# A change to a kernel

A Trainium2 kernel in raw Bass. Each change is traced through the code before it is run; then its result is given, and at the end why.

## The inputs

The reference program's inputs, by name, type and shape:

~~~text
x: float32 [12500, 16]
src: int32 [400000]
dst: int32 [400000]
edge_attr_3: float32 [400000, 3]
edge_attr_48: float32 [400000, 48]
edge_attr_8: float32 [400000, 8]
node_vec1: float32 [12500, 1]
L0_gnn_W_msg_tp: float32 [16, 8, 16]
L0_gnn_W_msg_lin: float32 [16, 16]
L0_gnn_W_upd_tp: float32 [16, 16, 16]
L0_gnn_W_upd_lin: float32 [16, 16]
L1_gnn_eps1: float32 []
L1_gnn_w1a: float32 [16, 16]
L1_gnn_b1a: float32 [16]
L1_gnn_w1b: float32 [16, 16]
L1_gnn_b1b: float32 [16]
L1_gnn_eps2: float32 []
L1_gnn_w2a: float32 [16, 16]
L1_gnn_b2a: float32 [16]
L1_gnn_w2b: float32 [16, 16]
L1_gnn_b2b: float32 [16]
L2_gnn_W: float32 [16, 16]
L2_gnn_b: float32 [16]
L3_gnn_fc0_w1: float32 [48, 48]
L3_gnn_fc0_b1: float32 [48]
L3_gnn_fc0_w2: float32 [48, 320]
L3_gnn_fc0_b2: float32 [320]
L3_gnn_fc1_w1: float32 [48, 48]
L3_gnn_fc1_b1: float32 [48]
L3_gnn_fc1_w2: float32 [48, 320]
L3_gnn_fc1_b2: float32 [320]
L3_gnn_bn0_gs: float32 [16]
L3_gnn_bn0_bs: float32 [16]
L3_gnn_bn0_gv: float32 [4]
L3_gnn_bn1_gs: float32 [16]
L3_gnn_bn1_bs: float32 [16]
~~~

## The kernel

This version passes the check below. Parts that the changes do not touch are left out, as marked.

~~~python
from contextlib import ExitStack
import concourse.bass as bass
import numpy as np
from concourse import mybir
ALU = mybir.AluOpType
ACT = mybir.ActivationFunctionType
AX = mybir.AxisListType
F32 = mybir.dt.float32
BF16 = mybir.dt.bfloat16
I32 = mybir.dt.int32
FP8 = mybir.dt.float8e4
P = 128
N_NODES = 12500
N_EDGES = 400000
F = 16
DE = 8
DH = 48
NV = 4
VF = 3 * NV
HS, HD = 8, 4
LOG_S, LOG_D = 10, 9
NGS = -(-N_NODES // (HS * P))
NGD = -(-N_NODES // (HD * P))
NB = NGS * NGD
NBLK = NGS * HS
NW = NBLK * F
EPP = N_EDGES // P
# ... lines 28 to 35 stand in the diff
NGR = NT // SB
NTURN = NGR // U
NCHUNK = -(-NT // P)
BANK = 512
LEAD = 24
HW = DH + 1
# ... lines 42 to 45 left out
ROW = 140
L_SRC, L_DST, L_CNT, L_VEC, L_PAIR = range(5)
# ... lines 48 to 50 left out
WS, WD = HS * F, HD * F
# ... lines 52 to 54 left out
WPAIR = HD * F2
Q = 125
QJ = EPP // Q
PB = 8
NIT = P // PB
CONSTS = {}
def build_constants():
# ... lines 62 to 71 left out
    at = 0
# ... lines 73 to 83 left out
class Kernel:
    def __init__(self, nc, ctx, ins, out):
        self.nc, self.ins, self.out, self.ctx = nc, ins, out, ctx
        self.sems = []
        self.rows_d = nc.dram_tensor("edge_rows", (P * NT, ROW), F32, kind="Internal").ap()
        self.meta_d = nc.dram_tensor("edge_index", (P, NSUB * 5 * SUB), F32, kind="Internal").ap()
        self.unit_d = nc.dram_tensor("edge_unit", (P, EPP * 3), F32, kind="Internal").ap()
        self.vec_d = nc.dram_tensor("vector_messages", (P, NT * VF), F32, kind="Internal").ap()
# ... lines 92 to 94 left out
    def c(self, name):
        at, n = CONSTS[name]
        return self.consts[:, at:at + n]
    def sb(self, name, shape, dt=F32, ctx=None):
        return (ctx or self.ctx).enter_context(self.nc.sbuf_tensor(name, shape, dt))
    def ps(self, ctx, name, shape, dt=F32):
        return ctx.enter_context(self.nc.psum_tensor(name, shape, dt))
    def sem(self, name):
        self.sems.append(self.nc.alloc_semaphore(name=name))
# ... lines 104 to 109 left out
def load_constants(K):
    nc = K.nc
    loaded = K.sem("consts_loaded")
    with nc.Block() as block:
        @block.sync
        def _(sp):
            sp.dma_start(K.consts[:], K.ins["consts"]).then_inc(loaded, 16)
            sp.wait_ge(loaded, 16)
def count_edges(K, sort_ctx):
    nc = K.nc
    K.base = K.sb("base", [P, NB], F32, sort_ctx)
    K.end = K.sb("end", [P, NB], F32, sort_ctx)
    with ExitStack() as ctx:
        def sb(name, shape, dt=F32):
            return K.sb(name, shape, dt, ctx)
# ... lines 125 to 128 left out
        src_h, dst_h = sb("src_h", [Q, P, QJ], I32), sb("dst_h", [Q, P, QJ], I32)
        ohs = sb("ohs", [Q, 2, PB // 2, QJ, NGS], BF16)
        ohd = sb("ohd", [Q, 2, PB // 2, QJ, NGD], BF16)
        zeros = sb("zeros", [P, BANK], BF16)
        zerof = sb("zerof", [P, NB])
        ones = sb("ones", [P, P])
        hist = src_h[:].bitcast(F32).rearrange("q p j -> q (p j)")[0:NGD, 0:NGS * P].rearrange(
            "d (s i b w) -> d s i b w", s=NGS, b=4, w=2)
        cnt = sb("cnt", [P, NB])
# ... lines 138 to 144 stand in the diff
        square = meta[:, :, 0, :]
        hist_ps = K.ps(ctx, "hist_ps", [P, 4, BANK])
        cnt_ps = K.ps(ctx, "cnt_ps", [P, BANK])
        tot_ps = K.ps(ctx, "tot_ps", [P, BANK])
# ... lines 149 to 154 left out
        pad_ready, tail_filled, last_ready, last_filled = (K.sem("a_pad_ready"), K.sem("a_tail_filled"),
# ... lines 156 to 160 left out
        rows_v = K.rows_d.rearrange("(p t) c -> p (t c)", p=P)
        TAIL = N_EDGES // P
        block = ctx.enter_context(nc.Block())
        @block.sync
        def _(sp):
            for t, n in ((src_h, "src"), (dst_h, "dst")):
                sp.dma_start(t[:], K.ins[n].rearrange("(p q j) -> q p j", p=P, q=Q)).then_inc(hist_loaded, 16)
            for t, n in ((src_i, "src"), (dst_i, "dst")):
                sp.dma_start(t[:], K.ins[n].rearrange("(p t) -> p t", p=P)).then_inc(idx_loaded, 16)
            sp.dma_start(vec[:].rearrange("p t c -> p (t c)"),
# ... lines 171 to 178 stand in the diff
            sp.wait_ge(tail_filled, n * 16)
            sp.wait_ge(meta_ready, 1)
            sp.dma_start(K.meta_d, meta[:].rearrange("p q c k -> p (q c k)")).then_inc(meta_stored, 16)
            sp.wait_ge(last_ready, 1)
            with sp.Fori(0, NGD) as r:
                vals = nc.values_load_multi_w_load_instructions(
                    last[0:1, bass.ds(r * NGS, NGS)], engines=(mybir.EngineType.SP,), min_val=0, max_val=(NT - 1) * ROW,
# ... lines 186 to 194 stand in the diff
                body(h, h, True)
            with eng.Fori(1, NIT) as turn:
                for h in range(2):
                    body(turn * 2 + h, h, False)
        @block.vector
        def _(v):
            step = Chain(v, dve_step)
            v.memset(pad[:], 0.0).then_inc(pad_ready, 1)
# ... lines 203 to 209 left out
            def one_hot(n, h, first):
                if not first:
                    v.wait_ge(hist_used, n - 1)
                some = bass.ds(n * (PB // 2 * QJ), PB // 2 * QJ)
# ... lines 214 to 232 left out
            for b in range(4):
                ins = v.tensor_copy(hist[:, :, :, b, :].rearrange("d s i w -> d i w s"),
                                    hist_ps[0:NGD, b, 0:NIT * 2 * NGS].rearrange("d (i w s) -> d i w s", w=2, s=NGS))
            ins.then_inc(hist_taken, 1)
            v.wait_ge(turned, 1)
            v.tensor_copy(cnt[:], cnt_ps[:, 0:NB]).then_inc(cnt_taken, 1)
            v.wait_ge(summed, 1)
# ... lines 240 to 249 stand in the diff
            v.wait_ge(act_norm, 1)
            step(v.tensor_scalar(norm, norm, 1e-12, None, ALU.add))
            step(v.reciprocal(norm, norm))
# ... lines 253 to 260 left out
            def step(ins):
                ins.then_inc(pool_step, 1)
# ... lines 263 to 274 left out
        def _(pe):
# ... lines 276 to 278 left out
            def count(turn):
                for h in range(2):
                    pe.wait_ge(ohd_ready, turn * 2 + h + 1)
# ... lines 282 to 298 left out
            pe.matmul(pre_ps[:, 0:NB], K.c("before"), cnt[:], start=True, stop=True).then_inc(summed, 1)
def place_edges(K):
    nc = K.nc
    with ExitStack() as ctx:
        def sb(name, shape, dt=F32):
            return K.sb(name, shape, dt, ctx)
# ... lines 305 to 319 left out
        offs = sb("offs", [P, 2, P], I32)
# ... lines 321 to 324 left out
        loaded = [K.sem(f"b_loaded{s}") for s in range(SLOTS)]
# ... lines 326 to 328 left out
        place_step, placed, copied, measured, filled = (K.sem("b_place_step"), K.sem("b_placed"), K.sem("b_copied"),
# ... lines 330 to 341 left out
        def _(sp):
            def load(q, s, first, turn):
# ... lines 344 to 348 left out
                sp.dma_start(meta[:, s].rearrange("p c k -> p (c k)"),
                             K.meta_d[:, bass.ds(q * (5 * SUB), 5 * SUB)]).then_inc(loaded[s], 16)
                sp.dma_start(unit[:, s].rearrange("p k c -> p (k c)"),
                             K.unit_d[:, bass.ds(q * (3 * SUB), 3 * SUB)]).then_inc(loaded[s], 16)
                sp.dma_start(attr[:, s, :], K.ins["edge_attr_48"].rearrange("(p t) c -> p (t c)", p=P)[
                    :, bass.ds(q * (SUB * DH), SUB * DH)]).then_inc(loaded[s], 16)
                sp.dma_start(a8[:, s, :], K.ins["edge_attr_8"].rearrange("(p t) c -> p (t c)", p=P)[
                    :, bass.ds(q * (SUB * DE), SUB * DE)]).then_inc(loaded[s], 16)
            turns(sp, load)
            sp.wait_ge(offs_ready, 1)
            for n in range(NL):
                first = n % 3 * NCHUNK
# ... lines 361 to 426 left out
        def _(act):
            act.wait_ge(const_ready, 1)
            act.wait_ge(rows_ready, 1)
            def fill(q, s, first, turn):
                act.wait_ge(loaded[s], turn * 64 + 64)
# ... lines 432 to 437 left out
                nc.scalar.copy(rows[:, s, :, C_A8:C_A8 + DE], a8[:, s, :].rearrange("p (k c) -> p k c", c=DE)
                               ).then_inc(copied, 1)
# ... lines 440 to 447 left out
                act.wait_ge(copied, q + 1)
# ... lines 449 to 451 left out
                nc.scalar.activation(lows[:, s, :, 4 * C_LOS:4 * C_LOS + 2 * P], far[:].rearrange("p k s n -> p k (s n)"),
                                     ACT.Relu, scale=-1.0, bias=K.c("one"), saturate=False).then_inc(filled, 1)
            turns(act, fill)
        @block.gpsimd
        def _(pool):
            def landed(turn, b, wrapped):
                pool.wait_ge(scattered[b], (turn - 1 if wrapped else turn) * (16 * SUB) + 16 * SUB)
            def scatter(q, s, first, turn):
                pool.wait_ge(filled, q + 1)
                pool.sem_inc(pool_go, 1)
                pool.wait_ge(placed, q + 1)
                pool.sem_inc(pool_go, 1)
                for k in range(SUB):
                    pool.indirect_dma_start(K.rows_d, bass.IndirectOffsetOnAxis(place[:, s, k:k + 1], axis=0),
                                            rows[:, s, k, :], None).then_inc(scattered[s], 16)
                    if k == 5 and not (first and s == 0):
                        landed(turn, (s - 1) % SLOTS, s == 0)
                        pool.sem_inc(slot_free, 1)
# ... lines 470 to 472 left out
class Group:
    def __init__(self, turn, m):
        at = 0 if turn is None else turn
        self.n, self.use = at * U + m, at + m // U
        self.k = m % U
def run_groups(eng, stages):
    def at(turn, m):
        for lag, stage in stages:
            if turn is not None or 0 <= m - lag < NGR:
                stage(Group(turn, m - lag))
    for m in range(U):
        at(None, m)
    with eng.Fori(1, NTURN) as turn:
        for m in range(U):
            at(turn, m)
    for m in range(NGR, NGR + max(lag for lag, _ in stages)):
        at(None, m)
class Pass:
    def __init__(self, K, name, ctx):
        self.K, self.nc, self.name, self.ctx = K, K.nc, name, ctx
        self.lead = {}
    def sb(self, n, shape, dt=F32):
        return self.K.sb(f"{self.name}_{n}", shape, dt, self.ctx)
# ... lines 496 to 502 left out
    def done(self, eng, s, n):
        eng.wait_ge(s, n + LEAD)
MOST = {L_SRC: (NGS - 1) * WS, L_DST: (NGD - 1) * WD, L_PAIR: (NGD - 1) * WPAIR,
        L_CNT: (NGD - 1) // (BANK // WCNT) * BANK + (BANK // WCNT - 1) * WCNT,
        L_VEC: (NGS - 1) // (BANK // WVEC) * BANK + (BANK // WVEC - 1) * WVEC}
# ... lines 508 to 515 stand in the diff
    def load(self, sp, half, h, first):
# ... lines 517 to 538 stand in the diff
    for h in range(U // CH):
        O.load(sp, h, h, True)
    for k in range(U):
        rows_load(k, k, True)
    with sp.Fori(1, NTURN) as turn:
        for k in range(U):
            if k % CH == 0:
                O.load(sp, turn * (U // CH) + k // CH, k // CH, False)
# ... lines 547 to 552 left out
def copy_pass(K, name, table, acc_out, cnt_out=None):
# ... lines 554 to 556 left out
    PER = BANK // WIDE
    NBANK = -(-NGD // PER)
    C0 = C_OHS
    SLAG, OPG = 2, 2 if counts else 1
    R2, R3 = 2, 3
    with ExitStack() as ctx:
        W = Pass(K, name, ctx)
# ... lines 564 to 567 left out
        ohT = W.sb("ohT", [P, R2, SB * P])
        ohlo = W.sb("ohlo", [P, R3, SB, P])
        masked = W.sb("masked", [P, R2, 2, BANK])
        msg = W.sb("msg", [P, R3, SB, F])
        outer = W.sb("outer", [P, R3, SB, WIDE])
        acc = W.ps("acc", [P, NBANK * BANK])
        turn_ps = W.ps("turn", [P, 2, BANK])
        gps = W.ps("gps", [P, 2, BANK])
        loaded = [W.sem(f"loaded{k}") for k in range(U)]
        W.sp_go, W.pe_go, W.act_go, W.pool_go = (W.sem(f"{e}_go") for e in ("sp", "pe", "act", "pool"))
        ready, flushed = W.sem("ready"), W.sem("flushed")
        turned, copied, gathered, masks, messages = (W.sem("turned"), W.sem("copied"), W.sem("gathered"), W.sem("masks"),
                                                     W.sem("messages"))
        converted, outers, scattered = W.sem("converted"), W.sem("outers"), W.sem("scattered")
        O = Offsets(W, L_SRC, L_CNT if counts else L_DST, SLAG)
        start, done = W.start, W.done
        rows_v = K.rows_d.rearrange("(p t) c -> p t c", p=P)
        block = ctx.enter_context(nc.Block())
        @block.sync
        def _(sp):
            def load(n, k, first):
# ... lines 589 to 595 left out
                sp.dma_start(rows[:, k, :, :], rows_v[:, bass.ds(n * SB, SB), C0:ROW]).then_inc(loaded[k], 16)
            load_loop(W, sp, load, O)
        @block.tensor
        def _(pe):
# ... lines 600 to 602 left out
            def turn(G, h):
                if h == 0:
                    pe.wait_ge(loaded[G.k], G.use * 16 + 16)
                    pe.sem_inc(W.pe_go, 1)
                done(pe, copied, G.n * 2 + h - 1)
                pe.sem_inc(W.pe_go, 1)
                for t in range(4):
                    ins = pe.matmul(turn_ps[:, h, t * P:(t + 1) * P],
                                    lows[:, G.k, h * 4 + t, 4 * (C_LOS - C0):4 * (C_LOS - C0) + P], ident[:],
                                    start=True, stop=True)
                ins.then_inc(turned, 1)
            def gather(G, h):
                if h == 0:
                    O.fetch(pe, G)
                done(pe, copied, G.n * 2 + h + 1)
                done(pe, masks, G.n * 2 + h - 1)
                for t in range(4):
                    ins = pe.matmul(gps[:, h, t * WS:(t + 1) * WS], ohT[:, G.k % R2, (h * 4 + t) * P:(h * 4 + t + 1) * P],
                                    table[:, bass.ds(O.at["gather"][h * 4 + t], WS)], start=True, stop=True)
                ins.then_inc(gathered, 1)
            def scatter(G, h):
                late = isinstance(G.n, int) and G.n + SLAG >= NGR
                if h == 0:
                    if late:
                        O.fetch(pe, Group(None, G.n + SLAG))
                    done(pe, outers, (G.n + 1) * OPG)
                    done(pe, converted, G.n + 1)
                    pe.sem_inc(W.pe_go, 1)
                for t in range(h * 4, h * 4 + 4):
                    ins = pe.matmul(acc[:, bass.ds(O.at["scatter"][t], WIDE)], ohlo[:, G.k % R3, t, :], outer[:, G.k % R3, t, :],
                                    start=False, stop=False, skip_group_check=True)
                if h == 1:
                    ins.then_inc(scattered, 1)
# ... lines 636 to 638 left out
        def _(v):
# ... lines 640 to 642 left out
            def mask(G, h):
                done(v, gathered, G.n * 2 + h + 1)
                v.tensor_tensor(masked[:, G.k % R2, h, :].rearrange("p (t f b) -> p t f b", t=4, f=F),
                                gps[:, h, :].rearrange("p (t f b) -> p t f b", t=4, f=F),
                                rows[:, G.k, h * 4:h * 4 + 4, C_OHS - C0:C_OHS - C0 + HS].unsqueeze(2).to_broadcast(
                                    [P, 4, F, HS]), ALU.mult).then_inc(masks, 1)
            def fold(G):
                done(v, masks, G.n * 2 + 2)
                done(v, outers, (G.n - R3 + 1) * OPG)
                v.tensor_reduce(msg[:, G.k % R3, :, :],
                                masked[:, G.k % R2, :, :].rearrange("p h (t f b) -> p (h t) f b", t=4, f=F), AX.X, ALU.add
                                ).then_inc(messages, 1)
            run_groups(v, [(1, lambda G: mask(G, 0)), (1, lambda G: mask(G, 1)), (1, fold)])
            done(v, scattered, NGR)
            for b in range(NBANK):
                first, n = b * PER, min(PER, NGD - b * PER)
# ... lines 659 to 664 left out
        def _(act):
            start(act, copied, converted)
            def copy_turned(G, h):
                done(act, turned, G.n * 2 + h + 1)
                done(act, gathered, (G.n - R2) * 2 + h + 1)
                nc.scalar.copy(ohT[:, G.k % R2, h * BANK:(h + 1) * BANK], turn_ps[:, h, :]).then_inc(copied, 1)
            def convert(G):
# ... lines 672 to 691 left out
def first_pass(K, name, table, acc_out):
# ... lines 693 to 695 left out
    SLAG = 4
    R2, R3 = 2, 3
    with ExitStack() as ctx:
        W = Pass(K, name, ctx)
# ... lines 700 to 703 left out
        ohT = W.sb("ohT", [P, R2, SB * P])
        ohlo = W.sb("ohlo", [P, R3, SB, P])
        masked = W.sb("masked", [P, R2, BANK])
        xg = W.sb("xg", [P, R3, SB * F])
        xT = W.sb("xT", [P, R2, P])
        prod = W.sb("prod", [P, R2, SB, DE * F])
        tsum = W.sb("tsum", [P, R2, SB * F])
        msg = W.sb("msg", [P, R3, SB, F])
        outer = W.sb("outer", [P, R3, SB, WS])
        acc = W.ps("acc", [P, NBANK * BANK])
        turn_ps = W.ps("turn", [P, BANK])
        gps = W.ps("gps", [P, BANK])
        y_ps = W.ps("y", [P, 2, BANK])
        loaded = [W.sem(f"loaded{k}") for k in range(U)]
        W.sp_go, W.pe_go, W.act_go, W.pool_go = (W.sem(f"{e}_go") for e in ("sp", "pe", "act", "pool"))
        ready = W.sem("ready")
        turned, copied, gathered, masks, folded = (W.sem("turned"), W.sem("copied"), W.sem("gathered"), W.sem("masks"),
                                                   W.sem("folded"))
        x_turned, x_copied, multiplied, products, sums = (W.sem("x_turned"), W.sem("x_copied"), W.sem("multiplied"),
                                                          W.sem("products"), W.sem("sums"))
        messages, converted, outers, scattered = W.sem("messages"), W.sem("converted"), W.sem("outers"), W.sem("scattered")
        O = Offsets(W, L_DST, L_SRC, SLAG)
        start, done = W.start, W.done
        rows_v = K.rows_d.rearrange("(p t) c -> p t c", p=P)
# ... lines 728 to 741 left out
        def _(pe):
# ... lines 743 to 745 left out
            def turn(G, h):
                if h == 0:
                    pe.wait_ge(loaded[G.k], G.use * 16 + 16)
                    pe.sem_inc(W.pe_go, 1)
                done(pe, copied, G.n * 2 + h)
                pe.sem_inc(W.pe_go, 1)
                for t in range(4):
                    ins = pe.matmul(turn_ps[:, t * P:(t + 1) * P],
                                    lows[:, G.k, h * 4 + t, 4 * (C_LOD - C0):4 * (C_LOD - C0) + P], ident[:],
                                    start=True, stop=True)
                ins.then_inc(turned, 1)
            def gather(G):
                O.fetch(pe, G)
                done(pe, copied, G.n * 2 + 2)
                done(pe, masks, G.n)
                for t in range(SB):
                    ins = pe.matmul(gps[:, t * WD:(t + 1) * WD], ohT[:, G.k % R2, t * P:(t + 1) * P],
                                    table[:, bass.ds(O.at["gather"][t], WD)], start=True, stop=True)
                ins.then_inc(gathered, 1)
# ... lines 765 to 775 left out
            def scatter(G, h):
                if h == 0:
                    late = isinstance(G.n, int) and G.n + SLAG >= NGR
                    if late:
                        O.fetch(pe, Group(None, G.n + SLAG))
                    done(pe, outers, G.n + 1)
                    done(pe, converted, G.n + 1)
                    pe.sem_inc(W.pe_go, 1)
                for t in range(h * 4, h * 4 + 4):
                    ins = pe.matmul(acc[:, bass.ds(O.at["scatter"][t], WS)], ohlo[:, G.k % R3, t, :], outer[:, G.k % R3, t, :],
                                    start=False, stop=False, skip_group_check=True)
                if h == 1:
                    ins.then_inc(scattered, 1)
# ... lines 789 to 791 left out
        def _(v):
# ... lines 793 to 801 left out
            def total(G):
                done(v, products, G.n + 1)
                done(v, messages, G.n - R2 + 1)
                v.tensor_reduce(tsum[:, G.k % R2, :].rearrange("p (t f) -> p t f", f=F),
                                prod[:, G.k % R2, :, :].rearrange("p t (f j) -> p t f j", f=F), AX.X, ALU.add
                                ).then_inc(sums, 1)
            def mask(G):
                done(v, gathered, G.n + 1)
                v.tensor_tensor(masked[:, G.k % R2, :].rearrange("p (t f b) -> p t f b", t=SB, f=F),
                                gps[:].rearrange("p (t f b) -> p t f b", t=SB, f=F),
                                rows[:, G.k, :, C_OHD - C0:C_OHD - C0 + HD].unsqueeze(2).to_broadcast([P, SB, F, HD]), ALU.mult
                                ).then_inc(masks, 1)
            def fold(G):
                done(v, masks, G.n + 1)
                done(v, x_turned, G.n - R3 + 1)
                v.tensor_reduce(xg[:, G.k % R3, :].rearrange("p (t f) -> p t f", f=F),
                                masked[:, G.k % R2, :].rearrange("p (t f b) -> p t f b", t=SB, f=F), AX.X, ALU.add
                                ).then_inc(folded, 1)
# ... lines 820 to 823 left out
        def _(act):
            start(act, copied, x_copied, messages, converted)
            def copy_turned(G, h):
                done(act, turned, G.n * 2 + h + 1)
                done(act, gathered, G.n - R2 + 1)
                nc.scalar.copy(ohT[:, G.k % R2, h * BANK:(h + 1) * BANK], turn_ps[:]).then_inc(copied, 1)
            def copy_x(G):
                done(act, x_turned, G.n + 1)
                done(act, multiplied, G.n - R2 + 1)
                nc.scalar.copy(xT[:, G.k % R2, :], y_ps[:, 0, 0:P]).then_inc(x_copied, 1)
            def message(G):
                done(act, sums, G.n + 1)
                done(act, outers, G.n - R3 + 1)
                nc.scalar.activation(msg[:, G.k % R3, :, :].rearrange("p t f -> p (t f)"), tsum[:, G.k % R2, :], ACT.Silu,
                                     scale=float(1.0 / np.sqrt(F * DE))).then_inc(messages, 1)
            def convert(G):
# ... lines 840 to 846 left out
        def _(pool):
            start(pool, outers)
            def spread(G):
                done(pool, messages, G.n + 1)
                done(pool, scattered, G.n - R3 + 1)
                nc.gpsimd.tensor_tensor(outer[:, G.k % R3, :, :].rearrange("p t (a f) -> p t a f", f=F),
                                        rows[:, G.k, :, C_OHS - C0:C_OHS - C0 + HS].unsqueeze(3).to_broadcast([P, SB, HS, F]),
                                        msg[:, G.k % R3, :, :].unsqueeze(2).to_broadcast([P, SB, HS, F]), ALU.mult
                                        ).then_inc(outers, 1)
            run_groups(pool, [(3, spread)])
# ... lines 857 to 864 stand in the diff
    TG = SB // HG
    NQ, NJ = (F + NV, F) if second else (F, F + NV)
    WN = NQ * NJ
    LIST = L_PAIR if second else L_DST
    with ExitStack() as ctx:
        W = Pass(K, name, ctx)
        attrs = W.sb("attrs", [P, U, SB, AW])
        rows = W.sb("rows", [P, U, SB, ROW - AW])
        lows = rows[:].bitcast(FP8)
        ident = W.sb("ident", [P, P], BF16)
# ... lines 875 to 881 stand in the diff
        prod = W.sb("prod", [P, R2, SB, WN])
        msg = W.sb("msg", [P, R3, SB, NJ])
        outer = W.sb("outer", [P, R3, SB, WS])
        if second:
# ... lines 886 to 890 left out
        misc = W.ps("misc", [P, BANK])
        gps = W.ps("gps", [P, BANK])
        w_ps = W.ps("w", [P, 2, BANK])
        loaded = [W.sem(f"loaded{k}") for k in range(U)]
        W.sp_go, W.pe_go, W.act_go, W.pool_go = (W.sem(f"{e}_go") for e in ("sp", "pe", "act", "pool"))
        ready = W.sem("ready")
        turned, copied, a_turned, a_copied, hidden, h_copied = (
            W.sem("turned"), W.sem("copied"), W.sem("a_turned"), W.sem("a_copied"), W.sem("hidden"), W.sem("h_copied"))
        gathered, masks, folded, weights, products, halved, messages = (
            W.sem("gathered"), W.sem("masks"), W.sem("folded"), W.sem("weights"), W.sem("products"), W.sem("halved"),
            W.sem("messages"))
# ... lines 902 to 904 left out
        O = Offsets(W, LIST, L_SRC, SLAG)
        start, done = W.start, W.done
        rows_v = K.rows_d.rearrange("(p t) c -> p t c", p=P)
        fc = 1 if second else 0
        NP = SB // 2
        block = ctx.enter_context(nc.Block())
        @block.sync
        def _(sp):
            def load(n, k, first):
# ... lines 914 to 924 left out
                sp.dma_start(attrs[:, k, :, :], rows_v[:, bass.ds(n * SB, SB), 0:AW]).then_inc(loaded[k], 16)
                sp.dma_start(rows[:, k, :, :], rows_v[:, bass.ds(n * SB, SB), AW:ROW]).then_inc(loaded[k], 16)
# ... lines 927 to 938 left out
        def _(pe):
# ... lines 940 to 942 left out
            def turn(G, h):
                if h == 0:
                    pe.wait_ge(loaded[G.k], G.use * 32 + 32)
                    pe.sem_inc(W.pe_go, 1)
                    done(pe, h_copied, G.n)
                else:
                    done(pe, copied, G.n * 2 + 1)
                pe.sem_inc(W.pe_go, 1)
                for t in range(4):
                    ins = pe.matmul(misc[:, t * P:(t + 1) * P], lows[:, G.k, h * 4 + t, 4 * (C_LOD - AW):4 * (C_LOD - AW) + P], ident[:],
                                    start=True, stop=True)
                ins.then_inc(turned, 1)
            def turn_attributes(G):
                done(pe, copied, G.n * 2 + 2)
                for i in range(NP):
                    ins = pe.transpose(misc[:, i * P:(i + 1) * P], attrs[:, G.k, 2 * i:2 * i + 2, :].rearrange("p t c -> p (t c)"), K.c("ident"))
                ins.then_inc(a_turned, 1)
            def hide(G):
                done(pe, a_copied, G.n + 1)
                pe.matmul(misc[:], K.w1[:, fc, :], aT[:], start=True, stop=True).then_inc(hidden, 1)
# ... lines 963 to 980 stand in the diff
                if h == 0:
                    late = isinstance(G.n, int) and G.n + SLAG >= NGR
                    if late:
                        O.fetch(pe, Group(None, G.n + SLAG))
# ... lines 985 to 987 left out
                for t in range(h * 4, h * 4 + 4):
                    ins = pe.matmul(acc[:, bass.ds(O.at["scatter"][t], WS)], ohlo[:, G.k % R3, t, :], outer[:, G.k % R3, t, :],
                                    start=False, stop=False, skip_group_check=True)
# ... lines 991 to 1001 stand in the diff
            v.memset(zero[:], 0.0)
            v.tensor_copy(ident[:], K.c("ident")).then_inc(ready, 1)
            def contract(G, i):
# ... lines 1005 to 1011 stand in the diff
                                q[:, G.k % R3, 2 * i:2 * i + 2, :].unsqueeze(2).to_broadcast([P, 2, NJ, NQ]), ALU.mult
# ... lines 1013 to 1046 stand in the diff
        def _(act):
            start(act, copied, a_copied, h_copied, converted)
            def copy_turned(G, h):
                done(act, turned, G.n * 2 + h + 1)
                done(act, gathered, (G.n - R2 + 1) * HG)
                nc.scalar.copy(ohT[:, G.k % R2, h * BANK:(h + 1) * BANK], misc[:]).then_inc(copied, 1)
            def copy_attributes(G):
                done(act, a_turned, G.n + 1)
                done(act, hidden, G.n)
# ... lines 1056 to 1069 stand in the diff
            half = NQ // 2
            def halve(G, h):
                done(pool, products, G.n * NP + 2 * h + 2)
                a = prod[:, G.k % R2, 4 * h:4 * h + 4, :].rearrange("p t (j q) -> p t j q", j=NJ)
                nc.gpsimd.tensor_tensor(a[:, :, :, 0:half], a[:, :, :, 0:half], a[:, :, :, half:NQ], ALU.add
                                        ).then_inc(halved, 1)
# ... lines 1076 to 1082 stand in the diff
                nc.gpsimd.tensor_tensor(vecs[:, G.k].rearrange("p t (j c) -> p t j c", c=3),
# ... lines 1084 to 1106 stand in the diff
    PER = BANK // WVEC
    NBANK = -(-NGS // PER)
    R3 = 3
    with ExitStack() as ctx:
        W = Pass(K, name, ctx)
# ... lines 1112 to 1118 left out
        loaded = [W.sem(f"loaded{k}") for k in range(U)]
        W.sp_go, W.pe_go, W.act_go, W.pool_go = (W.sem(f"{e}_go") for e in ("sp", "pe", "act", "pool"))
        ready = W.sem("ready")
        converted, beside, outers, scattered = W.sem("converted"), W.sem("beside"), W.sem("outers"), W.sem("scattered")
        O = Offsets(W, None, L_VEC, 0)
        start, done = W.start, W.done
        rows_v = K.rows_d.rearrange("(p t) c -> p t c", p=P)
        block = ctx.enter_context(nc.Block())
        @block.sync
        def _(sp):
            def load(n, k, first):
# ... lines 1130 to 1136 left out
                sp.dma_start(rows[:, k, :, :], rows_v[:, bass.ds(n * SB, SB), C0:C1]).then_inc(loaded[k], 16)
                sp.dma_start(vecs[:, k].rearrange("p t c -> p (t c)"), K.vec_d[:, bass.ds(n * (SB * VF), SB * VF)]
                             ).then_inc(loaded[k], 16)
            load_loop(W, sp, load, O)
        @block.tensor
        def _(pe):
# ... lines 1143 to 1145 left out
            def scatter(G):
                O.fetch(pe, G)
                done(pe, outers, G.n + 1)
                done(pe, beside, G.n + 1)
                pe.sem_inc(W.pe_go, 1)
                done(pe, converted, G.n + 1)
                for t in range(SB):
                    ins = pe.matmul(acc[:, bass.ds(O.at["scatter"][t], WVEC)], ohlo[:, G.k % R3, t, :],
                                    outer[:, G.k % R3, t, :], start=False, stop=False, skip_group_check=True)
                ins.then_inc(scattered, 1)
            run_groups(pe, [(0, scatter)])
        @block.vector
        def _(v):
            start(v, outers)
            v.memset(zero[:], 0.0).then_inc(ready, 1)
            def spread(G):
                v.wait_ge(loaded[G.k], G.use * 32 + 32)
# ... lines 1163 to 1168 left out
            for b in range(NBANK):
                first, n = b * PER, min(PER, NGS - b * PER)
# ... lines 1171 to 1176 left out
        def _(act):
            start(act, converted)
            def convert(G):
                act.wait_ge(loaded[G.k], G.use * 32 + 32)
# ... lines 1181 to 1187 left out
        def _(pool):
            start(pool, beside)
            def count(G):
                pool.wait_ge(loaded[G.k], G.use * 32 + 32)
# ... lines 1192 to 1201 left out
def setup_nodes(K):
    nc = K.nc
    K.x = K.sb("x", [P, NBLK, F])
    K.acc = K.sb("acc", [P, NW])
    K.keep = K.sb("keep", [P, NBLK, F])
    K.src_count = K.sb("src_count", [P, NBLK])
    K.dst_count = K.sb("dst_count", [P, NBLK])
    K.tab = K.sb("tab", [P, NBLK * F2])
    K.vectors = K.sb("vectors", [P, NBLK, F])
    K.bd = K.sb("bd", [P, len(BDS), P])
    K.vecs = K.sb("vecs", [P, len(VECS), F])
    K.wv = K.sb("wv", [P, 4, DE * F])
    K.w_upd = K.sb("w_upd", [P, UPB, F * F])
    K.w1 = K.sb("w1", [P, 2, P])
    K.w2 = K.sb("w2", [P, 2, (F + NV) * F])
    cleared, loaded, loaded2 = K.sem("n_cleared"), K.sem("n_loaded"), K.sem("n_loaded2")
    whole = N_NODES // P
# ... lines 1219 to 1230 left out
    at, _ = CONSTS["one"]
# ... lines 1232 to 1278 left out
    def __init__(self, K, name, linears=(), functions=(), totals=0):
        self.K, self.nc, self.name = K, K.nc, name
# ... lines 1281 to 1283 left out
        K, n, ctx = self.K, self.name, self.ctx
# ... lines 1285 to 1313 left out
    def total(self):
        self.n_tot += 1
        self.v.sem_inc(self.tot_in, 1)
        self.v.wait_ge(self.tot_out, self.n_tot)
        return self.lin_ps[:, 0:F]
    def start_vector(self, v):
        self.v, self.step = v, Chain(v, self.dve)
# ... lines 1321 to 1327 left out
    def table(self, a, blocks, first=0, width=F, wide=F):
# ... lines 1329 to 1331 left out
        v, step = self.v, self.step
# ... lines 1333 to 1342 left out
        K = self.K
# ... lines 1344 to 1395 left out
        prod = K.sb("n1_prod", [P, 4, F, F], F32, N.ctx)
# ... lines 1397 to 1432 left out
    step = N.step
# ... lines 1434 to 1484 left out
    step = N.step
# ... lines 1486 to 1537 left out
    whole = N_NODES // P
# ... lines 1539 to 1560 left out
        K = Kernel(nc, ctx, ins, out)
# ... lines 1562 to 1613 left out
    ins = {n[3:]: nc.dram_tensor(n, a.shape, mybir.dt.from_np(a.dtype), kind="ExternalInput").ap()
           for n, a in arrays.items()}
# ... lines 1616 to 1619 left out
~~~

## The check

Each version is built for the chip and then run in the instruction-level simulator with its race detector on. The run must end, and the outputs must be finite and agree with the reference within bounds. A version can fail by a data race, a semaphore race, a deadlock, NaN or inf, wrong values, a read of memory that it has not written, or a refusal by the build. The simulator fills memory that was never written with NaN and refuses most reads of bytes that still belong to an earlier tile. The race detector takes semaphore waits and drains, with what follows from them, as order. Queue order serves between TensorE's matmuls and transposes, except in the row-tile case below; on another engine it does not order a compute instruction's write after an earlier compute instruction's read, whatever the distance. It also counts as data races, when nothing orders them, two engines on one PSUM bank and 32-partition quadrant, reads included; two matmuls from different row tiles of one tiling mode into one bank and quadrant; and two Pool instructions in which different Q7 cores both read or both write the same 16 partitions, the cores being counted from each operand's start partition. A wait on an engine's compute instruction covers its earlier compute instructions. Most reads of SBUF or PSUM bytes last written under another tensor's name are refused, padding included.

## Change 1, to the kernel above

~~~diff
--- before.py
+++ after.py
@@ -28,8 +28,8 @@
 SUB = 25
 SLOTS = 5
 NSUB = EPP // SUB
-NT_MAX = (N_EDGES + NB * (P - 1)) // P
-SB = 8
+SB, LOG_SB = 8, 3
+NT_MAX = (N_EDGES + NB * (P - 1)) // P + NGS * (SB - 1)
 U = 6
 CH = 3
 NT = -(-NT_MAX // (SB * U)) * SB * U
@@ -138,7 +138,9 @@
         cnt_i = sb("cnt_i", [P, NB], I32)
         tiles = sb("tiles", [P, NB])
         last_f, last = sb("last_f", [1, NB]), sb("last", [1, NB], I32)
-        pad = sb("pad", [P, 4, ROW])
+        side_f, side = sb("side_f", [1, NGS]), sb("side", [1, NGS], I32)
+        span_f, span_i, fill = sb("span_f", [P, NGS]), sb("span_i", [P, NGS], I32), sb("fill", [P, NGS])
+        pad = sb("pad", [P, SB, ROW])
         norm = sb("norm", [P, EPP])[:]
         norm_q = norm.rearrange("p (q k) -> p q k", k=SUB)
         vec_q = vec[:].rearrange("p (q k) c -> p q k c", k=SUB)
@@ -171,8 +173,8 @@
                          K.ins["edge_attr_3"].rearrange("(p t) c -> p (t c)", p=P)).then_inc(vec_loaded, 16)
             sp.wait_ge(pad_ready, 1)
             n = 0
-            for t in range(TAIL, NT, 4):
-                w = min(4, NT - t) * ROW
+            for t in range(TAIL, NT, SB):
+                w = min(SB, NT - t) * ROW
                 n += 1
                 sp.dma_start(rows_v[:, t * ROW:t * ROW + w], pad[:].rearrange("p t c -> p (t c)")[:, 0:w]
                              ).then_inc(tail_filled, 16)
@@ -186,9 +188,14 @@
                     skip_runtime_bounds_check_because="made on the chip, clamped")[1]
                 for val in vals:
                     sp.dma_start(rows_v[:, bass.ds(val, ROW)], pad[:, 0, :]).then_inc(last_filled, 16)
+            ends = nc.values_load_multi_w_load_instructions(
+                side[0:1, :], engines=(mybir.EngineType.SP,), min_val=0, max_val=(NT - SB) * ROW,
+                skip_runtime_bounds_check_because="made on the chip, clamped")[1]
+            for val in ends:
+                sp.dma_start(rows_v[:, bass.ds(val, SB * ROW)], pad[:].rearrange("p t c -> p (t c)")).then_inc(last_filled, 16)
             sp.wait_ge(unit_ready, 1)
             sp.dma_start(K.unit_d, vec[:].rearrange("p t c -> p (t c)")).then_inc(meta_stored, 16)
-            sp.wait_ge(last_filled, NB * 16)
+            sp.wait_ge(last_filled, (NB + NGS) * 16)
             sp.wait_ge(meta_stored, 32)
         def halves(eng, body):
             for h in range(2):
@@ -240,10 +247,19 @@
             step(v.tensor_scalar(cnt_i[:], tot_ps[:, 0:NB], float(P - 1), None, ALU.add))
             step(v.tensor_scalar(cnt_i[:], cnt_i[:], 7, None, ALU.logical_shift_right))
             step(v.tensor_copy(tiles[:], cnt_i[:]))
+            by_src = tiles[:].rearrange("p (s d) -> p s d", d=NGD)
+            step(v.tensor_reduce(span_f[:], by_src, AX.X, ALU.add))
+            step(v.tensor_scalar(span_i[:], span_f[:], float(SB - 1), None, ALU.add))
+            step(v.tensor_scalar(span_i[:], span_i[:], LOG_SB, None, ALU.logical_shift_right))
+            step(v.tensor_copy(fill[:], span_i[:]))
+            step(v.scalar_tensor_tensor(fill[:], fill[:], float(SB), span_f[:], ALU.mult, ALU.subtract))
+            step(v.tensor_tensor(by_src[:, :, NGD - 1], by_src[:, :, NGD - 1], fill[:], ALU.add))
             step(v.tensor_tensor_scan(K.end[:], tiles[:], zerof[:], 0.0, ALU.add, ALU.add))
             step(v.tensor_tensor(K.base[:], K.end[:], tiles[:], ALU.subtract))
             step(v.tensor_scalar(last_f[:], K.end[0:1, :], -1.0, 0.0, ALU.add, ALU.max))
             step(v.tensor_scalar(last[:], last_f[:], float(ROW), None, ALU.mult))
+            step(v.tensor_scalar(side_f[:], K.end[0:1, NGD - 1:NB:NGD], float(-SB), 0.0, ALU.add, ALU.max))
+            step(v.tensor_scalar(side[:], side_f[:], float(ROW), None, ALU.mult))
             v.sem_inc(last_ready, 1)
             step(v.tensor_scalar(K.base[:], K.base[:], float(P), None, ALU.mult))
             step(v.tensor_tensor(K.base[:], K.base[:], pre_ps[:, 0:NB], ALU.add))
@@ -508,8 +524,14 @@
 class Offsets:
     def __init__(self, W, gather, scatter, slag):
         self.W, self.slag, self.steps = W, slag, NGR + slag
-        self.sides = [(s, n) for s, n in (("gather", gather), ("scatter", scatter)) if n is not None]
-        self.buf = W.sb("offs", [1, U // CH, CH, len(self.sides) * SB], I32)
+        self.sides = []
+        width = 0
+        for side, n in (("gather", gather), ("scatter", scatter)):
+            if n is not None:
+                count = 1 if n in (L_SRC, L_VEC) else SB
+                self.sides.append((side, n, width, count))
+                width += count
+        self.buf = W.sb("offs", [1, U // CH, CH, width], I32)
         self.loaded = [W.sem(f"offs_loaded{h}") for h in range(U // CH)]
         self.fetched = W.sem("offs_fetched")
         self.at = {}
@@ -517,22 +539,24 @@
         if not first:
             self.W.done(sp, self.fetched, half - U // CH + 1)
             sp.sem_inc(self.W.sp_go, 1)
-        for s, (side, n) in enumerate(self.sides):
+        for side, n, at, count in self.sides:
             begin = OPAD - (self.slag * SB if side == "scatter" else 0)
-            sp.dma_start(self.buf[0:1, h, :, s * SB:(s + 1) * SB],
+            sp.dma_start(self.buf[0:1, h, :, at:at + count],
                          self.W.K.offs_d[n:n + 1, bass.ds(half * (CH * SB) + begin, CH * SB)].rearrange(
-                             "o (i t) -> o i t", t=SB)).then_inc(self.loaded[h], 16)
+                             "o (i t) -> o i t", t=SB)[:, :, 0:count],
+                         allow_slow_non_contiguous=count == 1).then_inc(self.loaded[h], 16)
     def fetch(self, pe, G):
         h, i = G.k // CH, G.k % CH
         if i == 0:
             pe.wait_ge(self.loaded[h], G.use * (16 * len(self.sides)) + 16 * len(self.sides))
             pe.sem_inc(self.W.pe_go, 1)
         values = self.W.nc.values_load_multi_w_load_instructions(
-            self.buf[0:1, h, i, :], engines=(mybir.EngineType.PE,), min_val=0, max_val=max(MOST[n] for _, n in self.sides),
+            self.buf[0:1, h, i, :], engines=(mybir.EngineType.PE,), min_val=0, max_val=max(MOST[n] for _, n, _, _ in self.sides),
             skip_runtime_bounds_check_because="made on the chip, clamped")[1]
-        for s, (side, n) in enumerate(self.sides):
-            self.at[side] = [self.W.nc.s_assert_within(v, 0, MOST[n], skip_runtime_bounds_check_because="made on the chip, clamped")
-                             for v in values[s * SB:(s + 1) * SB]]
+        for side, n, at, count in self.sides:
+            some = [self.W.nc.s_assert_within(v, 0, MOST[n], skip_runtime_bounds_check_because="made on the chip, clamped")
+                    for v in values[at:at + count]]
+            self.at[side] = some * (SB // count)
         if i == CH - 1:
             pe.sem_inc(self.fetched, 1)
 def load_loop(W, sp, rows_load, O):
@@ -857,8 +881,8 @@
 def tensor_pass(K, name, second, table, acc_out):
     nc = K.nc
     NBANK = -(-NGS * WS // BANK)
-    SLAG = 4
-    R2, R3 = 2, 3
+    SLAG, WLAG = 4, 3
+    R2, R3, RH = 2, 3, 4
     FG = F2 if second else F
     WG = HD * FG
     HG = 2 if second else 1
@@ -875,7 +899,7 @@
         zero = W.sb("zero", [P, BANK], BF16)
         ohT = W.sb("ohT", [P, R2, SB * P])
         aT = W.sb("aT", [P, SB // 2 * P])
-        hT = W.sb("hT", [P, R3, SB // 2 * P])
+        hT = W.sb("hT", [P, RH, SB // 2 * P])
         ohlo = W.sb("ohlo", [P, R3, SB, P])
         masked = W.sb("masked", [P, SB, WG])
         z = W.sb("z", [P, R3, SB, FG])
@@ -963,18 +987,21 @@
             def gather(G, h):
                 if h == 0:
                     O.fetch(pe, G)
-                    done(pe, copied, G.n * 2 + 2)
-                done(pe, masks, G.n * HG + h)
-                for t in range(TG):
-                    ins = pe.matmul(gps[:, t * WG:(t + 1) * WG], ohT[:, G.k % R2, (h * TG + t) * P:(h * TG + t + 1) * P],
-                                    table[:, bass.ds(O.at["gather"][h * TG + t], WG)], start=True, stop=True)
-                ins.then_inc(gathered, 1)
+                done(pe, copied, G.n * 2 + h + 1)
+                if h < HG:
+                    done(pe, masks, G.n * HG + h)
+                for t in range(h * 4, h * 4 + 4):
+                    to = t % TG * WG
+                    ins = pe.matmul(gps[:, to:to + WG], ohT[:, G.k % R2, t * P:(t + 1) * P],
+                                    table[:, bass.ds(O.at["gather"][t], WG)], start=True, stop=True)
+                if t % TG == TG - 1:
+                    ins.then_inc(gathered, 1)
             def edge_weights(G, i):
                 if i == 0:
                     done(pe, h_copied, G.n + 1)
                 done(pe, products, G.n * NP + i)
                 for g in range(2):
-                    ins = pe.matmul(w_ps[:, g, 0:WN], hT[64 * g:64 * g + HW, G.k % R3, i * P:(i + 1) * P],
+                    ins = pe.matmul(w_ps[:, g, 0:WN], hT[64 * g:64 * g + HW, G.k % RH, i * P:(i + 1) * P],
                                     K.w2[64 * g:64 * g + HW, fc, :], start=True, stop=True)
                 ins.then_inc(weights, 1)
             def scatter(G, h):
@@ -991,11 +1018,11 @@
                 if h == 1:
                     ins.then_inc(scattered, 1)
             def weights_of(i):
-                return 2, lambda G: edge_weights(G, i)
-            run_groups(pe, [(0, lambda G: turn(G, 0)), weights_of(0), (0, lambda G: turn(G, 1)), (1, lambda G: gather(G, 0)),
-                            weights_of(1), (0, turn_attributes)] + ([(1, lambda G: gather(G, 1))] if second else []) +
-                       [(1 + SLAG, lambda G: scatter(G, 0)), weights_of(2), (0, hide), (1 + SLAG, lambda G: scatter(G, 1)),
-                        weights_of(3)])
+                return WLAG, lambda G: edge_weights(G, i)
+            run_groups(pe, [(0, lambda G: turn(G, 0)), weights_of(0), (1, lambda G: gather(G, 0)),
+                            (0, lambda G: turn(G, 1)), weights_of(1), (1 + SLAG, lambda G: scatter(G, 0)),
+                            (0, turn_attributes), weights_of(2), (1, lambda G: gather(G, 1)),
+                            (0, hide), weights_of(3), (1 + SLAG, lambda G: scatter(G, 1))])
         @block.vector
         def _(v):
             start(v, masks, folded, products, messages, dotted)
@@ -1005,7 +1032,7 @@
                 done(v, weights, G.n * NP + i + 1)
                 if i == 0:
                     done(v, dotted if second else folded, G.n + 1)
-                    done(v, messages, G.n - R2 + 1)
+                    done(v, messages, (G.n - R2 + 1) * 2)
                 q = zj if second else z
                 v.tensor_tensor(prod[:, G.k % R2, 2 * i:2 * i + 2, :].rearrange("p t (j q) -> p t j q", j=NJ),
                                 w_ps[:, :, 0:WN].rearrange("p t (j q) -> p t j q", j=NJ),
@@ -1013,34 +1040,40 @@
                                 ).then_inc(products, 1)
             def mask(G, h):
                 done(v, gathered, G.n * HG + h + 1)
+                done(v, folded, (G.n - 1) * HG + h + 1)
                 v.tensor_tensor(masked[:, h * TG:(h + 1) * TG, :].rearrange("p t (f b) -> p t f b", f=FG),
                                 gps[:, 0:TG * WG].rearrange("p (t f b) -> p t f b", t=TG, f=FG),
                                 rows[:, G.k, h * TG:(h + 1) * TG, C_OHD - AW:C_OHD - AW + HD].unsqueeze(2).to_broadcast(
                                     [P, TG, FG, HD]), ALU.mult).then_inc(masks, 1)
-            def fold(G):
-                done(v, masks, (G.n + 1) * HG)
+            def fold(G, h):
+                done(v, masks, G.n * HG + h + 1)
                 if second:
                     done(v, vectors, G.n - R3 + 1)
-                v.tensor_reduce(z[:, G.k % R3, :, :], masked[:].rearrange("p t (f b) -> p t f b", f=FG), AX.X, ALU.add
+                v.tensor_reduce(z[:, G.k % R3, h * TG:(h + 1) * TG, :],
+                                masked[:, h * TG:(h + 1) * TG, :].rearrange("p t (f b) -> p t f b", f=FG), AX.X, ALU.add
                                 ).then_inc(folded, 1)
             def dot(G):
                 done(v, vectors, G.n + 1)
                 v.tensor_copy(zj[:, G.k % R3, :, 0:F], z[:, G.k % R3, :, 0:F])
                 v.tensor_reduce(zj[:, G.k % R3, :, F:NQ], zv[:].rearrange("p t (j c) -> p t j c", c=3), AX.X, ALU.add
                                 ).then_inc(dotted, 1)
-            def total(G):
-                done(v, halved, (G.n + 1) * 2)
+            def total(G, h):
+                done(v, halved, G.n * 2 + h + 1)
                 done(v, outers, G.n - R3 + 1)
-                v.tensor_reduce(msg[:, G.k % R3, :, :], prod[:, G.k % R2, :, :].rearrange(
+                v.tensor_reduce(msg[:, G.k % R3, 4 * h:4 * h + 4, :], prod[:, G.k % R2, 4 * h:4 * h + 4, :].rearrange(
                     "p t (j q) -> p t j q", j=NJ)[:, :, :, 0:NQ // 2], AX.X, ALU.add).then_inc(messages, 1)
             def contract_of(i):
-                return 2, lambda G: contract(G, i)
+                return WLAG, lambda G: contract(G, i)
+            def total_of(h):
+                return WLAG + 1, lambda G: total(G, h)
             if second:
-                run_groups(v, [(2, dot), contract_of(0), (1, lambda G: mask(G, 0)), contract_of(1), (3, total),
-                               (1, lambda G: mask(G, 1)), contract_of(2), (1, fold), contract_of(3)])
+                run_groups(v, [(3, dot), contract_of(0), total_of(0), (2, lambda G: fold(G, 0)),
+                               contract_of(1), (1, lambda G: mask(G, 0)),
+                               contract_of(2), total_of(1), (2, lambda G: fold(G, 1)),
+                               contract_of(3), (1, lambda G: mask(G, 1))])
             else:
-                run_groups(v, [contract_of(0), (1, lambda G: mask(G, 0)), contract_of(1), (3, total), contract_of(2),
-                               (1, fold), contract_of(3)])
+                run_groups(v, [contract_of(0), total_of(0), contract_of(1), total_of(1),
+                               contract_of(2), (2, lambda G: fold(G, 0)), contract_of(3), (1, lambda G: mask(G, 0))])
             done(v, scattered, NGR)
             v.tensor_copy(acc_out[:], acc[:, 0:NW])
         @block.scalar
@@ -1056,14 +1089,14 @@
                 nc.scalar.copy(aT[:], misc[:]).then_inc(a_copied, 1)
             def take_hidden(G):
                 done(act, hidden, G.n + 1)
-                done(act, weights, (G.n - R3 + 1) * NP)
-                nc.scalar.activation(hT[:, G.k % R3, :], misc[:], ACT.Relu).then_inc(h_copied, 1)
+                done(act, weights, (G.n - RH + 1) * NP)
+                nc.scalar.activation(hT[:, G.k % RH, :], misc[:], ACT.Relu).then_inc(h_copied, 1)
             def convert(G):
                 done(act, scattered, G.n - R3 + 1)
                 act.sem_inc(W.act_go, 1)
                 nc.scalar.copy(ohlo[:, G.k % R3, :, :], lows[:, G.k, :, 4 * (C_LOS - AW):4 * (C_LOS - AW) + P]).then_inc(converted, 1)
-            run_groups(act, [(0, lambda G: copy_turned(G, 0)), (0, lambda G: copy_turned(G, 1)), (0, copy_attributes), (3, convert),
-                             (0, take_hidden)])
+            run_groups(act, [(0, lambda G: copy_turned(G, 0)), (0, lambda G: copy_turned(G, 1)), (0, copy_attributes),
+                             (0, take_hidden), (4, convert)])
         @block.gpsimd
         def _(pool):
             start(pool, halved, outers, vectors)
@@ -1076,7 +1109,7 @@
             def unit(G):
                 return attrs[:, G.k, :, C_R:C_R + 3].unsqueeze(2).to_broadcast([P, SB, NV, 3])
             def vector_messages(G):
-                done(pool, messages, G.n + 1)
+                done(pool, messages, G.n * 2 + 2)
                 if not (isinstance(G.n, int) and G.n < U):
                     pool.wait_ge(stored[G.k], G.use * 16)
                     pool.sem_inc(W.pool_go, 1)
@@ -1084,23 +1117,23 @@
                                         msg[:, G.k % R3, :, F:NJ].unsqueeze(3).to_broadcast([P, SB, NV, 3]), unit(G), ALU.mult
                                         ).then_inc(vectors, 1)
             def project(G):
-                done(pool, folded, G.n + 1)
+                done(pool, folded, (G.n + 1) * HG)
                 done(pool, dotted, G.n)
                 nc.gpsimd.tensor_tensor(zv[:].rearrange("p t (j c) -> p t j c", c=3),
                                         z[:, G.k % R3, :, F:FG].rearrange("p t (j c) -> p t j c", c=3), unit(G), ALU.mult
                                         ).then_inc(vectors, 1)
             def spread(G):
-                done(pool, messages, G.n + 1)
+                done(pool, messages, G.n * 2 + 2)
                 done(pool, scattered, G.n - R3 + 1)
                 nc.gpsimd.tensor_tensor(outer[:, G.k % R3, :, :].rearrange("p t (a f) -> p t a f", f=F),
                                         rows[:, G.k, :, C_OHS - AW:C_OHS - AW + HS].unsqueeze(3).to_broadcast([P, SB, HS, F]),
                                         msg[:, G.k % R3, :, 0:F].unsqueeze(2).to_broadcast([P, SB, HS, F]), ALU.mult
                                         ).then_inc(outers, 1)
-            first = [(3, lambda G: halve(G, 1)), (2, lambda G: halve(G, 0))]
+            halves = [(WLAG + 1, lambda G: halve(G, 1)), (WLAG, lambda G: halve(G, 0))]
             if second:
-                run_groups(pool, first[0:1] + first[1:] + [(3, spread), (1, project)])
+                run_groups(pool, halves + [(2, project), (WLAG + 1, spread)])
             else:
-                run_groups(pool, first + [(3, vector_messages), (3, spread)])
+                run_groups(pool, halves + [(WLAG + 1, vector_messages), (WLAG + 1, spread)])
 def vector_pass(K, name, acc_out, cnt_out):
     nc = K.nc
     C0, C1 = C_OHS, C_LOD
~~~

### Trace

**Step 1. The diff in order.**
- Constants: `LOG_SB`; `NT_MAX` grows by `NGS * (SB - 1)`.
- `count_edges`: new `side_f`, `side`, `span_f`, `span_i`, `fill`; `pad` goes from 4 to `SB` tiles.
- SP: tail loop steps by 8; 13 `ends` DMAs go to `rows_v`; `last_filled` target is `(NB + NGS) * 16`.
- DVE: each source block's tile count is rounded up to 8.
- `Offsets`: one value per group for `L_SRC`/`L_VEC`, with `width`, `at`, `count`.
- `tensor_pass`: `WLAG` 3, `RH` 4, `hT` has four slots; PE `gather` is split and reordered; DVE `fold`/`total` are split; `messages` and `folded` counts change; `convert` goes to lag 4; Pool lags move.

**Step 2. Constants.** NGS = ceil(12500/1024) = 13, NGD = 25, NB = 325. `NT_MAX` = 441275//128 + 91 = 3447 + 91 = 3538. NT = 74·48 = 3552, NGR = 444, NTURN = 74, NCHUNK = 28. Three lists take 84 of the 128 partitions in `offs`, so they fit. Rounding adds at most 7 tiles to each of 13 blocks, which is the 91 added.

**Step 3. Rounding arithmetic.** A span of 267 gives 274, shifted by 3 = 34, fill = 34·8 − 267 = 5. That is added to bin (s, 24), so every `end` at a block's last bin is a multiple of 8. Values stay far below 2^24, and each op goes through `step`. `side` is written before `v.sem_inc(last_ready, 1)`, and SP waits for that. Shapes agree: `by_src[:, :, NGD - 1]` and `fill` are both [P, 13]; `K.end[0:1, 24:325:25]` has 13 elements.

**Step 4. Are all padded tiles written?** The real partial tile of bin (s, 24) is at end−1−fill, with fill ≤ 7, so it lies in end−8..end−1, which the `ends` DMA covers. Other bins keep their `last` DMA. The tail loop covers 3125..3551 in 54 DMAs, the last with w = 3·ROW. No row is left unwritten. `last_filled` gets 325 + 13 DMAs of 16, matching the wait.

**Step 5. Are those DRAM writes ordered with each other?** The `Fori` loop issues `sp.dma_start(rows_v[:, bass.ds(val, ROW)], pad[:, 0, :])` for tile end−1 of each bin. Next comes `sp.dma_start(rows_v[:, bass.ds(val, SB * ROW)], ...)` for tiles end−8..end−1 of each block. For s = 0 with end 272, bin 24's `last` DMA writes elements 271·140..272·140 of each partition's row. The `ends` DMA writes 264·140..272·140. They overlap in one tile on all 128 partitions, and the same holds for every nonempty block. Tail DMAs are closed off by `sp.wait_ge(tail_filled, n * 16)`. Between `last` and `ends` the diff shows only a values load, with no `last_filled` wait; that wait comes after both. The Trainium skill's DMA page says that two DMAs through the same engine are not ordered, and only the completion semaphore gives order. This is an unordered write after write in DRAM. Both carry the zeros of `pad`, so values are unaffected, but the accesses are unordered. The `ends` DMAs do not overlap one another, since blocks are multiples of 8.

**Step 6. Offsets.** First pass: gather L_DST has 8 at 0, scatter L_SRC has 1 at 8, width 9. Source `[:, :, 0:1]` is [1, 3, 1], as is the destination. `some * 8` restores eight entries. The slag shift is 4·8 tiles, keeping groups aligned, and every group lies in one source block by step 3. L_CNT keeps eight. Semaphore totals still count one DMA per side. The lines that compute the lists are left out.

**Step 7. PE in `tensor_pass`, trip T.** `gather(T-1,0)` waits for `copied` 2(T−1)+1, half one for 2(T−1)+2; both come from trip T−1. First form: HG = 1, TG = 8, half zero waits for masks T−1, half one writes columns 256..511 and increments. DVE reads `gps` only after that increment. Second form: `gather(T-1,1)` waits for `masks` 2(T−1)+1. DVE does `mask(T-1,0)` before contract 2, needing only w0, w1 and gather zero, all issued earlier by PE. No cycle arises. `misc` still passes turn 0, copy, turn 1, copy, attributes, hide.

**Step 8. Rings.** `hT`: `take_hidden(T)` waits for weights (T−3)·4, so slot T%4's readers in group T−4 are finished; PE issued those in T−1. `ohT`: gathered (T−1)·HG covers group T−2. `prod`: `contract(T-3,0)` waits for messages 2(T−4), both totals of T−5. `msg`: `total(T-4)` waits for outers T−6, covering group T−7. `outer`: scattered T−6 covers T−7 likewise.

**Step 9. DVE write after its own read.** `fold(T-2)` overwrites z slot (T−5)%3. Is `contract(T-5)` ordered? Trip T's contract 0 waits for weights of T−3, and PE waited for products 4(T−3) before those. In the second form `dotted` and `vectors` waits cover `dot` and `project`. `masked` is guarded by `done(v, folded, (G.n - 1) * HG + h + 1)`, whose fold is earlier in the same trip.

**Step 10. Pool and scatter.** `halve(T-4,1)` needs contract 3 from T−1; `halve(T-3,0)` needs contract 1 of T; `project(T-2)` needs fold half one of T, which follows `total(T-4,1)` and its already issued `halve`. `spread(T-4)` needs messages 2(T−4)+2. PE's `scatter(T-5)` needs `spread(T-5)` and `convert(T-5)`, both from trip T−1. The fetch in `gather(T-1,0)` precedes scatter. The slot-reuse waits and vector store of SP are left out, so they carry no verdict.

**Step 11. Space.** `pad` grows by 2240 bytes and small rows by about 260; `hT` grows by 2048. Totals cannot be formed from the printed lines.

**Step 12. Weighing.** The pipeline changes trace clean. The fault is step 5: `last` and `ends` DMAs certainly write the same DRAM rows without an intervening wait. It arises in `count_edges`, ahead of any pass. Since both sources are identical zeros, only the race detector would object. The doubt is whether it tracks register-addressed DMA writes from one queue. The forecast is a data race.

Verdict before the run: it fails with a data race (chance of passing: 42 in 100).

### Result

The version failed with a data race.

~~~text
RaceCondition: Single-core race (core 0)
WRITE(edge_rows) without proper synchronization with prior op WRITE(edge_rows) that updates a_last_filled to 400, but this WRITE only waited on a_last_filled >= 0. Both are SDMA packets (numbered per (queue, engine) ring, over the whole run, in the order their producers registered them): prior is packets on HWDGE queue of SP (qSPDynamicHW) engines 0,1,2,3,4,5,6,7,8,9,10,11,12,13,14,15 (#85 on engine 0); current is packets on HWDGE queue of SP (qSPDynamicHW) engines 0,1,2,3,4,5,6,7,8,9,10,11,12,13,14,15 (#386 on engine 0): same ring (engine 0), but no packet from #85 up to (not including) #386  [cut]
Prior Instruction I-230 :  SP DMACopy out=[dt.float32@edge_rows_set:R[SP_tmp_228][[497280, 128], [1, 140]], R64[SP_bcreg1_lo:SP_bcreg1_hi]] in=[dt.float32@pad_set:[[1120, 128], [1, 140]], R64[SP_bcreg1_lo:SP_bcreg1_hi]] queue=qSPDynamicHW mode=Copy oob_is_err=True cce_op=AluOpType.bypass single_packet=False ant_dge_precooked=True  update:S[a_last_filled]+=16
Current Instruction I-265 :  SP DMACopy out=[dt.float32@edge_rows_set:R[SP_tmp_263][[497280, 128], [1, 1120]], R64[SP_bcreg1_lo:SP_bcreg1_hi]] in=[dt.float32@pad_set:[[1120, 128], [1, 1120]], R64[SP_bcreg1_lo:SP_bcreg1_hi]] queue=qSPDynamicHW mode=Copy oob_is_err=True cce_op=AluOpType.bypass single_packet=False ant_dge_precooked=True  update:S[a_last_filled]+=16
~~~

## Trying a fix

Step 5 found this fault. I-230, 140 elements wide, raises `a_last_filled` to 400, so it is the 25th `last` DMA, bin 24; I-265, 1120 wide, is an `ends` DMA. A wait for all `NB` `last` DMAs must precede `ends`. The message is cut.

~~~diff
--- before.py
+++ after.py
@@ -189,4 +189,5 @@
                 for val in vals:
                     sp.dma_start(rows_v[:, bass.ds(val, ROW)], pad[:, 0, :]).then_inc(last_filled, 16)
+            sp.wait_ge(last_filled, NB * 16)
             ends = nc.values_load_multi_w_load_instructions(
                 side[0:1, :], engines=(mybir.EngineType.SP,), min_val=0, max_val=(NT - SB) * ROW,
~~~

The loop issues 25 · 13 = 325 DMAs of 16, so `last_filled` reaches 5200 with no help from `ends`, and every `last` write has landed before an `ends` write starts. The later increments follow the wait, so they do not race with it; the final target of 5408 still holds. No space is added. The remaining risk is a second fault in the reordered passes or in left-out slot waits, which the first failure hid; the printed waits trace clean. Chance of passing: 84 in 100.

The patched version gave wrong values.

~~~text
output 0 (12500, 16): relative error 6.984e-01 (under 2e-2 is asked for); farthest at (2769, 11): 1.3829214572906494 for -2.4443209171295166
~~~

### A second try, on top of the first

The race is gone, so the first patch held; it had hidden another fault, which now shows in output 0, as at (2769, 11). `hT` is indexed by `G.k % RH`, and `G.k` is the group modulo `U` = 6. With `RH` = 4 the slots run 0, 1, 2, 3, 0, 1 and start again: groups 4 and 6 share slot 0, and 5 and 7 slot 1. `take_hidden` of group 6 runs in trip 6 and waits only for `weights` 12, groups 0 to 2. `edge_weights` of group 4 runs in trip 7 and reads group 6's values. Write and read stay ordered by `h_copied`, so no race is reported. The line `R2, R3, RH = 2, 3, 4` set it off. `RH` must divide `U`; `U` also keeps a slot beyond `WLAG`. `R2` and `R3` divide it.

~~~diff
--- before.py
+++ after.py
@@ -884,5 +884,5 @@
     NBANK = -(-NGS * WS // BANK)
     SLAG, WLAG = 4, 3
-    R2, R3, RH = 2, 3, 4
+    R2, R3, RH = 2, 3, U
     FG = F2 if second else F
     WG = HD * FG
~~~

Each of six consecutive groups gets its own `hT` slot, and `take_hidden` waits for `weights` up to group n − 6, the slot's previous user, long issued by then. The lowest wait is −20 + 24 = 4, still not negative. `hT` grows by 4096 bytes per partition; the full total cannot be formed, though the printed tensors leave room. A further wrong value is possible, but the other rings trace clean. Chance of passing: 88 in 100.

The patched version passed the check.

Both runs bear out their causes: the wait ended the race and exposed the wrong values, and `RH = U` ended those; the patched version was not run on a chip. The second hunk cures; the first only quiets the check, since both writes carry the same zeros. The first gives up overlap between `last` and `ends` DMAs; the second costs 4096 bytes per partition in `hT`, and the change's ring of four. The first forecast's "the printed waits trace clean" was false: `take_hidden` waited for too few `weights`.

## Why change 1 failed

The Trainium skill's DMA page gives the deciding rule: the writes of DMAs through one queue are not ordered, and a wait for the full completion count orders them. Before the change the `last` DMAs of nonempty bins wrote different tiles, so one wait at the end sufficed.

On a chip this pair is harmless: both copy zeros from `pad`, and the final `last_filled` wait covers both (not run).

The second fault has another rule. A ring wait counts back by groups, so the slot's previous user must lie at least the ring size back. An index taken from a counter already modulo `U` gives that only if the size divides `U`. Before the change `hT` had `R3` = 3 slots, which divides 6. With four, PE passes `h_copied` 7 before it reads group 4, so it gets group 6's data: wrong values on a chip too (not run).

The trace in hindsight. Step 5 decided the first fault, and the first run settles step 12's doubt: register-addressed DMA writes on one queue are tracked.

Step 8 is false where it says "slot T%4's readers in group T−4 are finished". The slot is `G.k % RH`, not T%4, so group 6 overwrites group 4, not group 2. The count of 12 ends with group 2, while group 4's four `weights` end at 20. Step 12's "The pipeline changes trace clean" falls with it; the patched version repairs this with `RH = U`.

To carry over. When a DMA is added over rows that earlier DMAs fill, on the same queue or another, look for a completion wait between them; the check asks for it even if the data is identical. When a ring is resized and its slot comes from a counter already taken modulo U, check that the ring size divides U.
